# A change to a kernel

A Trainium2 kernel in raw Bass. Each change is traced through the code before it is run; then its result is given, and at the end why.

## The inputs

From the reference program:

~~~python
kernel_name = 'mk_perceiver_d2_seqx_r8_75a08e'
~~~

The reference program's inputs, by name, type and shape:

~~~text
x: float32 [8, 32, 256]
ctx_2048: float32 [8, 512, 256]
mask_BxS2_bk0: bool [8, 512]
L0_xattn_ln_w: float32 [256]
L0_xattn_ln_b: float32 [256]
L0_xattn_wq: float32 [2048, 256]
L0_xattn_wq_scale: float32 []
L0_xattn_q_in_scale: float32 [256]
L0_xattn_wqx: float32 [2048, 256]
L0_xattn_wqx_scale: float32 []
L0_xattn_qx_in_scale: float32 [256]
L0_xattn_wk: float32 [1024, 256]
L0_xattn_wk_scale: float32 []
L0_xattn_k_in_scale: float32 [256]
L0_xattn_wv: float32 [1024, 256]
L0_xattn_wv_scale: float32 []
L0_xattn_v_in_scale: float32 [256]
L0_xattn_w_kv_x: float32 [2048, 256]
L0_xattn_qln_w: float32 [128]
L0_xattn_qln_b: float32 [128]
L0_xattn_kln_w: float32 [128]
L0_xattn_kln_b: float32 [128]
L0_xattn_qxln_w: float32 [128]
L0_xattn_qxln_b: float32 [128]
L0_xattn_kxln_w: float32 [128]
L0_xattn_kxln_b: float32 [128]
L0_xattn_wproj: float32 [256, 4096]
L0_xattn_proj_w_scale: float32 []
L0_xattn_proj_in_scale: float32 []
L0_xattn_proj_smooth: float32 [4096]
L0_attn_Wxproj: float32 [129, 256]
L0_attn_Winproj: float32 [64, 256]
L0_attn_Woutproj: float32 [256, 64]
L0_attn_conv_w: float32 [256, 1, 4]
L0_attn_conv_b: float32 [256]
L0_attn_A_log: float32 [64]
L0_attn_D: float32 [256]
L0_ffn_Wr: float32 [256, 8]
L0_ffn_Wg: float32 [8, 256, 256]
L0_ffn_Wu: float32 [8, 256, 256]
L0_ffn_Wd: float32 [8, 256, 256]
L1_attn_Wq: float32 [256, 256]
L1_attn_Wk: float32 [256, 64]
L1_attn_Wv: float32 [256, 64]
L1_attn_Wo: float32 [256, 256]
L1_ffn_lut: float32 [16]
L1_ffn_gate_idx: int32 [688, 256]
L1_ffn_up_idx: int32 [688, 256]
L1_ffn_down_idx: int32 [256, 688]
~~~

## The kernel

This version passes the check below. Parts that the changes do not touch are left out, as marked.

~~~python
from contextlib import ExitStack
import concourse.bass as bass
from concourse import mybir
fp32 = mybir.dt.float32
fp32r = mybir.dt.float32r
bf16 = mybir.dt.bfloat16
u16 = mybir.dt.uint16
u8 = mybir.dt.uint8
i32 = mybir.dt.int32
ALU = mybir.AluOpType
ACT = mybir.ActivationFunctionType
AX = mybir.AxisListType.X
DS = bass.DynSlice
B, S, C, NK = 8, 32, 256, 512
T = B * S
TT, CT, KT = T // 128, C // 128, NK // 128
G, HPG, D = 8, 2, 128
NH = G * HPG
NCH = 6
VARIANT = [0, 0, 1, 3, 3, 2]
SCALED = [0, 1, 3, 2]
EPS = 1e-5
SSM = 64
NE = 8
INTER, IPAD = 688, 768
IT = IPAD // 128
# ... lines 27 to 33 stand in the diff
                  ("kln_b", 1), ("qxln_w", 1), ("qxln_b", 1), ("kxln_w", 1), ("kxln_b", 1), ("smooth", 2 * NH),
                  ("conv_w", 4 * CT), ("conv_b", CT), ("ssm_d", CT), ("w_scale", 4), ("proj_w_scale", 1),
                  ("proj_in_scale", 1), ("lut", LUTN), ("a_log", 1)]:
    COL[_name] = slice(_n, _n + _w)
    _n += _w
NVEC = _n
CONST, _n = {}, 0
for _name, _w in [("ident", 128), ("ones", 128), ("center", 128), ("mixed", S), ("cos", S), ("sin", S), ("iota", LUTN)]:
    CONST[_name] = slice(_n, _n + _w)
    _n += _w
NCONST = _n
FRONT, LOOP, LAST, TAIL, LATE = range(5)
WORDS = [
    ("consts", NCONST, FRONT, LATE), ("vec", NVEC, FRONT, LATE), ("small", 960, FRONT, LATE),
# ... lines 48 to 51 left out
    ("sq", 512, FRONT, LAST), ("qfront", 1024, FRONT, LAST),
# ... lines 53 to 55 left out
    ("raw", 2 * TT * 1024, FRONT, FRONT), ("xs", 4 * CT * T, FRONT, FRONT), ("lnT", CT * T, FRONT, FRONT),
    ("kT", G * T, FRONT, FRONT), ("v", TT * 1024, FRONT, FRONT), ("attn", 4 * 512, FRONT, FRONT),
    ("s", 2 * KT * NK, LOOP, LAST, "wch"), ("catx", NH * T, LOOP, LAST, "zu"),
    ("px", CT * NH * 64, LOOP, LAST, "catc"), ("qtmp", 1280, LOOP, LAST, "catc"),
    ("vecs", 5 * NK, LOOP, LAST, "raw"), ("ctx_hi1", CT * NK, LOOP, LAST, "raw"),
    ("keys", B * KT * C, TAIL, LATE, "catc"),
    ("lutw", NLUT, LOOP, LATE, "xs"), ("luttmp", 3 * CT * IPAD, LOOP, LATE),
# ... lines 63 to 65 left out
    ("hpad", CT * B * (S + 3), TAIL, TAIL),
# ... lines 67 to 69 left out
    ("rotact", 4 * 1024, LATE, LATE), ("probs", 2 * TT * NK, LATE, LATE),
]
def place():
# ... lines 73 to 83 left out
    return at, max(p + w for p, w, _, _ in done)
# ... lines 85 to 97 left out
def build(nc, io, out):
    ctx = ExitStack()
    with ctx:
        at, words = place()
        size = {name: w for name, w, *_ in WORDS}
        size["A"], at["A"] = size["A_first"] + size["A_last"], at["A_first"]
        def tensor(name, dtype):
            with ExitStack() as stack:
                if at[name]:
                    stack.enter_context(nc.sbuf_tensor(f"below_{name}_{dtype}", [128, at[name]], fp32))
                return stack.enter_context(nc.sbuf_tensor(f"{name}_{dtype}", [128, size[name]], dtype))
        tensors = {(name, fp32): tensor(name, fp32) for name in size}
        for name in ("wkc", "wkT", "ctx_hi0", "ctx_hi1", "ctxT_ring", "A_hi", "A", "catx", "A_first", "beta", "gu_a", "gu_b", "gu_hi", "hT_hi",
# ... lines 111 to 113 left out
        def sem(name):
            return ctx.enter_context(nc.semaphore(name))
        def buf(name, *dims, skip=0, dtype=fp32):
            n = 1
            for d in dims:
                n *= d
            wide = {fp32: 1, fp32r: 1, i32: 1, bf16: 2, u8: 4}[dtype]
            v = tensors[name, dtype if dtype == fp32r else fp32][:, skip:skip + -(-n // wide)]
            if dtype not in (fp32, fp32r):
                v = v.bitcast(dtype)
            if len(dims) == 2:
                return v.rearrange("p (a b) -> p a b", a=dims[0])
            if len(dims) == 3:
                return v.rearrange("p (a b c) -> p a b c", a=dims[0], b=dims[1])
            return v
        def bank(n, *dims):
            v = PS[:, n * 512:(n + 1) * 512]
            if len(dims) == 2:
                return v[:, 0:dims[0] * dims[1]].rearrange("p (a b) -> p a b", a=dims[0])
            if len(dims) == 3:
                return v[:, 0:dims[0] * dims[1] * dims[2]].rearrange("p (a b c) -> p a b c", a=dims[0], b=dims[1])
            return v
        consts, vec = buf("consts", NCONST), buf("vec", NVEC)
        def const(name):
            return consts[:, CONST[name]]
        def col(name, i=0):
            return vec[:, COL[name].start + i:COL[name].start + i + 1]
        ident, ones = const("ident"), const("ones")
        _at = [0]
        def small(*dims):
# ... lines 144 to 146 left out
            v = buf("small", *dims, skip=_at[0])
# ... lines 148 to 169 left out
        h, hT = buf("h", TT, C), buf("hT", CT, T)
        ld_const, ld_x, ld_wkn, ld_wkT, ld_wvT = (sem(n) for n in ("ld_const", "ld_x", "ld_wkn", "ld_wkT", "ld_wvT"))
        ld_chunk = [sem("ld_chunk0"), sem("ld_chunk1")]
        ld_wpc, ld_wpx = sem("ld_wpc"), sem("ld_wpx")
        ld_idx = [sem("ld_idx0"), sem("ld_idx1"), sem("ld_idx2")]
# ... lines 175 to 180 stand in the diff
        wpx_hi_ready, wpx_split = sem("wpx_hi_ready"), sem("wpx_split")
        wk_hi_ready, wk_split = sem("wk_hi_ready"), sem("wk_split")
        ctx_hi_ready, ctx_split, A_hi_ready, A_split = (sem(n) for n in ("ctx_hi_ready", "ctx_split", "A_hi_ready",
                                                                         "A_split"))
        z_act, deviations, y_core = (sem(n) for n in ("z_act", "deviations", "y_core"))
        xs_ready, wk_centered, bk_ready = sem("xs_ready"), sem("wk_centered"), sem("bk_ready")
        proj_full, proj_read = sem("proj_full"), sem("proj_read")
        z_ready = sem("z_ready")
        ring_full = sem("ring_full")
        ring_read = {"act": sem("ring_read_act"), "dve": sem("ring_read_dve")}
        shifted_core, exp_core, weights_core = (sem(n) for n in ("shifted_core", "exp_core", "weights_core"))
        core_full, core_added = sem("core_full"), sem("core_added")
        eps_ready, loop_over = sem("eps_ready"), sem("loop_over")
        ld_ctxT, ld_ctx = [sem("ld_ctxT0"), sem("ld_ctxT1")], [sem("ld_ctx0"), sem("ld_ctx1")]
        kx_full, sq_ready, krstd_ready, krs_ready, beta_turned = (sem(n) for n in ("kx_full", "sq_ready", "krstd_ready",
                                                                                   "krs_ready", "beta_turned"))
        st_full, scaled, sum_read, mxf_ready, tr_full, m_ready, mb_full = (sem(n) for n in (
            "st_full", "scaled", "sum_read", "mxf_ready", "tr_full", "m_ready", "mb_full"))
        shifted, p_ready, psum_ready, sum_full, r_ready, pctx, px_ready = (sem(n) for n in (
            "shifted", "p_ready", "psum_ready", "sum_full", "r_ready", "pctx", "px_ready"))
        v_full, v_read, catx_ready, proj_out = (sem(n) for n in ("v_full", "v_read", "catx_ready", "proj_out"))
        idx_ready, bits_ready, lut_leaf, lut_term = (sem(n) for n in ("idx_ready", "bits_ready", "lut_leaf", "lut_term"))
        lut_added = [sem("lut_added0"), sem("lut_added1"), sem("lut_added2")]
        def chunk_reads(n, q):
            return 4 * (n - (n > 2)) + q + 1
        class Steps:
# ... lines 207 to 215 left out
            def over(self, turns):
                assert self.k == self.per, self.k
                self.base, self.k = self.start + turns * self.per, 0
# ... lines 219 to 233 left out
        def act_rstd(act, step, n, k, src=None, scale=1.0):
            act.wait_ge(ln_var, k + 1)
            step(nc.scalar.activation(rs0[:, 0:n], mv[:, 0:n, 1] if src is None else src, ACT.Ln, scale=scale, bias=eps))
            nc.scalar.activation(rs0[:, 0:n], rs0[:, 0:n], ACT.Exp, scale=-0.5).then_inc(ln_rstd, 1)
        y_bf = buf("qfront", 1024, dtype=bf16)
# ... lines 239 to 251 stand in the diff
        wch = [buf("wch", CT, 1024), buf("wch", CT, 1024, skip=2048)]
        wpc = buf("zu", NH, C)
        raw = [buf("raw", TT, 1024), buf("raw", TT, 1024, skip=2048)]
        RAW_SLOT = {0: 0, 1: 1, 2: 0, 3: 1, 4: 0}
        lnT, xs = buf("lnT", CT, T), buf("xs", 4, CT, T)
        zlnT, kT, v = buf("zu", 8, T), buf("kT", G, T), buf("v", TT, 1024)
        zq = [zlnT, buf("xs", 8, T)]
        at_s = [buf("attn", 16, 32, skip=1024 * n) for n in range(2)]
        at_p = [buf("attn", 16, 32, skip=1024 * n + 512) for n in range(2)]
        y_all = [buf("wch", 8, T, skip=2048 + 1024 * n, dtype=bf16) for n in range(2)]
# ... lines 262 to 264 left out
        A = buf("A", B, CT, NH * S)
        beta = buf("beta", 4, T)
        ctxT = [buf("ctxT_ring", CT, NK), buf("ctxT_ring", CT, NK, skip=CT * NK)]
        keysr = [buf("ctx_ring", KT, C), buf("ctx_ring", KT, C, skip=KT * C)]
        sS = [buf("s", KT, NK), buf("s", KT, NK, skip=KT * NK)]
        sq = buf("sq", 1024, dtype=bf16)
        mx, nm, R = buf("vecs", 512), buf("vecs", 512, skip=512), buf("vecs", 512, skip=1024)
        ps2 = buf("vecs", 2, 512, skip=1536)
        px = buf("px", CT, NH, 64)
        catx = buf("catx", NH, T, dtype=fp32r)
# ... lines 275 to 284 left out
        ctx_lo = [buf("ctxT_ring", CT, NK, skip=k * CT * NK, dtype=fp32r) for k in range(2)]
        A_hi = buf("A_hi", CT, NK, dtype=fp32r)
        A_lo = buf("A", B, CT, NH * S, dtype=fp32r)
# ... lines 288 to 290 left out
        busy = consts[:, 0:256].bitcast(bf16)
        def keep_clock(n, nb):
            for _ in range(n):
                nc.tensor.matmul(bank(nb), busy[:, 0:128], busy, start=True, stop=True)
        def loop_pe(pe, turn, mix_core, scores_core):
            def step(b, k, pair=None, prev=True, more=True, late_pair=None):
                scores(b, k)
                if prev:
                    mix(b - 1, 1 - k, 0)
                maxima(b)
                if prev:
                    mix(b - 1, 1 - k, 1)
                    total(b - 1)
                spread(b)
                if pair is not None:
                    values(pair, 0)
                    values(pair, 1)
                if late_pair is not None:
                    keys(b + 1, 1 - k, range(2))
                    values(late_pair, 0)
                    values(late_pair, 1)
                    keys(b + 1, 1 - k, range(2, KT))
                elif more:
                    keys(b + 1, 1 - k)
# ... lines 315 to 336 left out
            def keys(b, k, tiles=range(KT)):
                pe.wait_ge(ctx_split, b + 1)
                for t in tiles:
                    n = 4 * b + t
                    for hf in range(2):
                        if not (isinstance(b, int) and n == 0):
                            pe.wait_ge(sq_ready, 2 * n + hf - 1)
                        last = product(bank(hf), k, t, wk_hi[:, :, hf * 512:hf * 512 + 512],
                                       wk_lo[:, :, hf * 512:hf * 512 + 512])
# ... lines 346 to 360 left out
            def spread(b):
                pe.wait_ge(m_ready, b + 1)
                for j in range(4):
                    last = nc.tensor.transpose(bank(4, 4, 128)[:, j, :], mshift[:, j:j + 1].broadcast_to([128, 128]), ident)
# ... lines 365 to 379 left out
            def project_core(parts):
# ... lines 381 to 383 left out
                for part in parts:
                    pe.wait_ge(catc_ready, part + 1)
# ... lines 386 to 391 left out
            def project_out(j, heads, after):
                pe.wait_ge(catx_ready, after)
                for i in heads:
                    if j == 0 and i % 4 == 0:
                        pe.wait_ge(wpx_split, i // 4 + 1)
                    cat = catx[:, i, j * 128:j * 128 + 128]
# ... lines 398 to 401 left out
            def values(p, hf):
                if hf == 0:
# ... lines 404 to 407 left out
                for g in range(4 * hf, 4 * hf + 4):
                    for c in range(CT):
                        last = nc.tensor.matmul(bank(3 if hf else 7)[:, (g % 4) * 128:(g % 4 + 1) * 128],
# ... lines 411 to 436 left out
            def values_of(k, nb, groups):
                for g in groups:
                    for c in range(CT):
                        last = nc.tensor.matmul(bank(nb)[:, g * 64:(g + 1) * 64], wvT[:, c, g * D:(g + 1) * D],
                                                px[:, c, 2 * g:2 * g + 2, k * S:(k + 1) * S],
# ... lines 442 to 453 left out
            for hf in range(2):
                pe.wait_ge(px_ready, 16 + hf)
                values_of(1, 7 if hf else 3, range(4 * hf, 4 * hf + 4))
# ... lines 457 to 462 left out
        def loop_act(act, self_step, read_queries, core_exponentials, smooth):
# ... lines 464 to 466 left out
            def squares(b, k, t):
# ... lines 468 to 470 left out
                for hf in range(2):
                    act.wait_ge(kx_full, 2 * n + hf + 1)
                    if not (isinstance(b, int) and n == 0):
                        act.wait_ge(sq_ready, 2 * n + hf - 1)
                    for g in range(4):
                        last = nc.scalar.activation(sq[:, (4 * hf + g) * D:(4 * hf + g + 1) * D],
                                                    bank(hf)[:, g * D:(g + 1) * D], ACT.Square,
                                                    accum_out=ssq[:, k, t, 4 * hf + g:4 * hf + g + 1])
# ... lines 479 to 485 left out
            def step(b, k, prev=True, more=True, next_context=True):
                if more:
                    split_A(act, b + 1)
                if b:
                    for m in range(3):
                        leaf(act, b - 1, m)
                if prev:
                    inverse(b - 1)
                if next_context:
                    split_context(b + 2, k)
                if more:
                    for t in range(KT):
                        squares(b + 1, 1 - k, t)
                    key_rstd(b + 1, 1 - k)
                exponentials(b, k)
# ... lines 501 to 534 left out
        def leaf(act, k, m):
# ... lines 536 to 541 left out
            nc.scalar.activation(lutt[:, m, :], low_bit[:, m, :], ACT.Identity, scale=lut_gap[:, k:k + 1],
                                 bias=col("lut", 2 * k)).then_inc(lut_leaf, 1)
# ... lines 544 to 560 left out
        def lo_of_A(dve, b):
            dve.wait_ge(A_hi_ready, b + 1)
            nc.vector.tensor_tensor(A_lo[:, b, :, :], A[:, b, :, :], A_hi, ALU.subtract).then_inc(A_split, 1)
        def lo_of_context(dve, b, k):
            dve.wait_ge(ctx_hi_ready, b + 1)
            nc.vector.tensor_tensor(ctx_lo[k], ctxT[k], ctx_hi[k], ALU.subtract).then_inc(ctx_split, 1)
        def loop_dve(dve, self_step, quantize_core):
            def score_tiles(b, k):
                for t in range(KT):
# ... lines 570 to 573 left out
                    nc.vector.tensor_tensor(sS[k][:, t, :].rearrange("p (g q) -> p g q", g=G), score_bank(b, t, G, 64),
                                            krs[:, k, t, :].unsqueeze(2).broadcast_to([128, G, 64]), ALU.mult)\
# ... lines 576 to 583 left out
            def split_weights():
                for i in range(4):
                    dve.wait_ge(wpx_hi_ready, i + 1)
                    nc.vector.tensor_tensor(wpx_lo[:, 4 * i:4 * i + 4, :], wpx[:, 4 * i:4 * i + 4, :],
                                            wpx_hi[:, 4 * i:4 * i + 4, :], ALU.subtract).then_inc(wpx_split, 1)
            def step(b, k, pair=None, next_context=True, late_pair=None):
                score_tiles(b, k)
                lo_of_A(dve, b + 1)
                sums(b - 1, 1 - k)
                maxima(b)
                term(dve, b - 1, 0)
                shift(b, k)
                normalise(b - 1, 1 - k)
                if pair is not None:
                    read_values(pair, 0)
                    quantize_values(pair, 0)
                if next_context:
                    lo_of_context(dve, b + 2, k)
                if b == 4:
                    split_weights()
                term(dve, b - 1, 1)
                if pair is not None:
                    read_values(pair, 1)
                    quantize_values(pair, 1)
                term(dve, b - 1, 2)
                if late_pair is not None:
                    for hf in range(2):
                        read_values(late_pair, hf)
                        quantize_values(late_pair, hf)
                key_scale(b + 1, 1 - k)
# ... lines 614 to 636 left out
            def turn_beta():
                dve.wait_ge(catc_ready, 2)
# ... lines 639 to 656 left out
            def maxima(b):
# ... lines 658 to 660 left out
                nc.vector.tensor_tensor(mshift, mbeta, offset[:, b, :], ALU.subtract).then_inc(m_ready, 1)
            def shift(b, k):
                dve.wait_ge(mb_full, b + 1)
                nc.vector.tensor_tensor(sS[k], sS[k], bank(4).unsqueeze(1).broadcast_to([128, KT, 512]), ALU.subtract)\
                    .then_inc(shifted, 1)
            def normalise(b, k):
# ... lines 667 to 670 left out
                dve.wait_ge(pctx, 2 * b + 2)
                if k == 0 and not (isinstance(b, int) and b == 0):
                    dve.wait_ge(v_full, b)
                for c in range(CT):
                    nc.vector.tensor_tensor(px[:, c, :, k * S:(k + 1) * S], bank(5 + c, NH, S),
# ... lines 676 to 681 stand in the diff
                                        .broadcast_to([128, 8, 64]), ALU.mult).then_inc(v_read, 1)
            def quantize_values(p, hf):
                heads = slice(8 * hf, 8 * hf + 8)
                dve.wait_ge(v_read, 2 * p + hf + 2)
                self_step(nc.vector.tensor_scalar(y_q, y_q, FP8_MAX, -FP8_MAX, ALU.min, ALU.max))
                dst = catx[:, heads, DS(2 * S * p, 2 * S)]
                self_step(nc.vector.tensor_scalar(e_q.bitcast(u16), y_q.bitcast(u16), 0x7F80,
# ... lines 689 to 696 stand in the diff
            first_step()
            dve.wait_ge(bits_ready, 3)
            step(1, 1)
            step(2, 0)
            step(3, 1, pair=0)
            step(4, 0)
            step(5, 1, pair=1)
            step(6, 0, next_context=False, late_pair=2)
            score_tiles(7, 1)
            sums(6, 0)
            maxima(7)
            shift(7, 1)
            normalise(6, 0)
# ... lines 710 to 725 stand in the diff
            dve.wait_ge(r_ready, 8)
            self_step(nc.vector.scalar_tensor_tensor(nm, bank(2), -1.0, R, ALU.mult, ALU.mult))
            self_step(nc.vector.scalar_tensor_tensor(R, nm, 2.0, R, ALU.add, ALU.mult))
            dve.wait_ge(pctx, 15)
            nc.vector.tensor_tensor(px[:, 0, :, S:2 * S], bank(5, NH, S), R.rearrange("p (a q) -> p a q", a=NH),
# ... lines 731 to 734 left out
            for hf in range(2):
                heads = slice(8 * hf, 8 * hf + 8)
                nc.vector.tensor_tensor(px[:, 1, heads, S:2 * S], bank(6, NH, S)[:, heads, :],
                                        R.rearrange("p (a q) -> p a q", a=NH)[:, heads, :], ALU.mult).then_inc(px_ready, 1)
            term(dve, LUT_STEPS, 2)
            for hf in range(2):
                dve.wait_ge(v_full, 8 + hf)
                quantize_heads(7, 7 if hf else 3, slice(8 * hf, 8 * hf + 8))
                if hf == 0:
# ... lines 744 to 746 left out
            dve.wait_ge(catx_ready, 9)
# ... lines 748 to 750 left out
        def ssm(*dims):
# ... lines 752 to 754 left out
            view = buf("moe", *dims, skip=o_[0])
            o_[0] += n
            return view
        w_ssm, w_ssmo = buf("ssmw", CT, 4 * SSM), buf("ssmw", C, skip=4 * CT * SSM)[0:SSM, :]
        hpad, xc, diagD = buf("hpad", CT, B, S + 3), ssm(CT, T), ssm(CT, 128)
        sx, sy, sz, su, sa = (ssm(T)[0:SSM, :] for _ in range(5))
        wr = buf("ssmw", CT, NE, skip=4 * CT * SSM + C)
        assert o_[0] <= 2 * 2 * CT * T, o_
        wgu = [buf(name, 2, CT * C, skip=2 * k * CT * C) for name in ("gu_a", "gu_b") for k in range(2)]
        wdn = buf("down", NE, CT * C)
        wgu_lo = [buf(name, 2, CT * C, skip=2 * k * CT * C, dtype=fp32r) for name in ("gu_a", "gu_b") for k in range(2)]
        wgu_hi = [buf("gu_hi", 2, CT * C, skip=2 * k * CT * C, dtype=fp32r) for k in range(2)]
        hT_hi, hT_lo = buf("hT_hi", CT, T, dtype=fp32r), buf("hT_lo", CT, T, dtype=fp32r)
        hT_hi_ready, hT_split, gu_hi_ready, gu_split = (sem(n) for n in (
            "hT_hi_ready", "hT_split", "gu_hi_ready", "gu_split"))
        sg = [buf("moe", CT, T, skip=2 * k * CT * T) for k in range(2)]
        am = [buf("moe", CT, T, skip=(2 * k + 1) * CT * T) for k in range(2)]
        mask = buf("mask", TT, NK)
        negm = buf("mask", TT, NK, skip=TT * NK)
# ... lines 774 to 776 left out
        pT = buf("probs", TT, KT * 128, skip=TT * NK)
        r_ = [0]
        def rot(*dims):
            n = 1
            for d in dims:
                n *= d
            view = buf("rot", *dims, skip=r_[0])
            r_[0] += n
            return view
# ... lines 786 to 791 stand in the diff
        oT = buf("probs", 2, T, skip=1024)
        sgf, hm = buf("ffn", IT, T), buf("ffn", IT, T, skip=IT * T)
        ld_w = {n: sem("ld_" + n) for n in ("ssm", "keysT", "keys", "mask", "rot")}
        ld_e, ld_down = [sem(f"ld_experts{n}") for n in range(4)], sem("ld_down")
        first_ready, x_ready, turned, hT_ready, diag_d, hpad_zero = (sem(n) for n in (
            "first_ready", "x_ready", "turned", "hT_ready", "diag_d", "hpad_zero"))
        ssm_p, conv_ready, ssm_x, soft_in, soft_out, decay, hm_ready, ssm_out_full = (sem(n) for n in (
            "ssm_p", "conv_ready", "ssm_x", "soft_in", "soft_out", "decay", "hm_ready", "ssm_out_full"))
        route_full, gap_ready, gap_exp, gu_full, silu_ready, act_ready, down_full, moe_added = (sem(n) for n in (
            "route_full", "gap_ready", "gap_exp", "gu_full", "silu_ready", "act_ready", "down_full", "moe_added"))
        mask_ready, sc_full, sc_shift, sc_exp, pt_full, pt_ready, read_full = (sem(n) for n in (
            "mask_ready", "sc_full", "sc_shift", "sc_exp", "pt_full", "pt_ready", "read_full"))
        qkv_full, rot_ready, v_ready, rsc_full, rsc_shift, rsc_exp, rp_ready, rmix_full, oT_ready, wo_full = (
            sem(n) for n in ("qkv_full", "rot_ready", "v_ready", "rsc_full", "rsc_shift", "rsc_exp", "rp_ready",
                             "rmix_full", "oT_ready", "wo_full"))
        ffn_full, ffn_silu, ffn_ready, ffn_out, stored = (sem(n) for n in (
            "ffn_full", "ffn_silu", "ffn_ready", "ffn_out", "stored"))
        oT_ready_act, pt_ready_act = sem("oT_ready_act"), sem("pt_ready_act")
# ... lines 810 to 817 left out
        TURNED = {(1, 0): 5, (1, 1): 6, (2, 0): 6, (2, 1): 3, (3, 0): 2, (3, 1): 3, (4, 0): 4, (4, 1): 5, (5, 0): 1, (5, 1): 1}
        SCORED, PROBED, READ, KEYED, ASKED, VALUED = (6, 7), (0, 1), (2, 3), (6, 1), (7, 2), (0, 3)
# ... lines 820 to 822 left out
        def tail_sync(sp):
# ... lines 824 to 833 left out
            for j in range(TT):
                for b4 in range(4):
                    sp.dma_start(mask_raw[32 * b4:32 * b4 + 32, j, :],
                                 io["mask"][4 * j + b4:4 * j + b4 + 1, :].broadcast_to([32, NK // 4])).then_inc(ld_w["mask"], 16)
# ... lines 838 to 855 left out
        def tail_pe(pe):
            def turn_half(k, j):
                pe.wait_ge(ln_done, 2 * k + j)
                for c in range(CT):
                    last = nc.tensor.transpose(bank(TURNED[k, j], CT, 128)[:, c, :], h[:, j, c * 128:c * 128 + 128], ident)
                last.then_inc(turned, 1)
            turn_half(1, 0)
            keep_clock(8, 7)
# ... lines 864 to 866 left out
            for i in (2, 0, 1):
                o = bank(2 + i // 2)[0:SSM, (i % 2) * T:(i % 2) * T + T]
                for c in range(CT):
                    last = nc.tensor.matmul(o, w_ssm[:, c, i * SSM:(i + 1) * SSM], hpad[:, c, :, 3:S + 3],
# ... lines 871 to 889 left out
            keep_clock(11, 6)
# ... lines 891 to 950 left out
            def read_scores(j):
                pe.wait_ge(hT_ready, 4 + j)
                for c in range(CT):
                    for b in range(4 * j, 4 * j + 4):
                        q0 = 32 * (b % 4)
                        last = nc.tensor.matmul(bank(SCORED[j])[q0:q0 + 32, :], hT[:, c, b * S:b * S + S], keysT_all[:, c, b, :],
# ... lines 957 to 983 left out
            def rotary_inputs(j):
                t = slice(128 * j, 128 * j + 128)
                pe.wait_ge(hT_ready, 6 + j)
                for a in range(2):
                    for c in range(CT):
                        last = nc.tensor.matmul(bank(KEYED[j], 4, 128)[:, a, :], wk_r[:, a * CT + c, :], hT[:, c, t],
                                                start=c == 0, stop=c == CT - 1)
                last.then_inc(qkv_full, 1)
                for a in range(4):
                    for c in range(CT):
                        last = nc.tensor.matmul(bank(ASKED[j], 4, 128)[:, a, :], wq_r[:, c, a * 128:(a + 1) * 128],
# ... lines 995 to 1000 left out
            def rotary_scores(j):
                pe.wait_ge(rot_ready, j + 1)
                if j:
                    pe.wait_ge(rsc_shift, 1)
                for g in range(4):
                    for b in range(4 * j, 4 * j + 4):
                        q0 = 32 * (b % 4)
                        last = nc.tensor.matmul(bank(4 + g)[q0:q0 + 32, 0:128],
                                                kr[32 * g:32 * g + 32, b * S:b * S + S],
                                                qr[32 * g:32 * g + 32, :, b * S:b * S + S], start=True, stop=True)
# ... lines 1011 to 1039 left out
            keep_clock(8, 2)
# ... lines 1041 to 1080 left out
        def tail_act(act, step):
# ... lines 1082 to 1087 left out
            for c in range(CT):
                last = nc.scalar.activation(diagD[:, c, :], ident, ACT.Copy, scale=col("ssm_d", c))
            last.then_inc(diag_d, 1)
            first_rstd(1)
            step(nc.scalar.activation(negA[0:SSM, :], col("a_log")[0:SSM, :], ACT.Exp))
# ... lines 1093 to 1145 left out
            def turn_heads(j):
                act.wait_ge(rmix_full, j + 1)
                for b4 in range(4):
                    last = nc.scalar.copy(oT[:, :, 128 * j + 32 * b4:128 * j + 32 * b4 + 32], bank(MIXED[j][b4], 8, 2, S)[:, 0])
# ... lines 1150 to 1187 left out
        def tail_dve(dve, step):
            def norm():
                dve.wait_ge(x_ready, XC["ssm"])
                stats(dve, step, TT, [x[:, j, :] for j in range(TT)], 8)
                for j in range(TT):
                    nc.vector.tensor_scalar(h[:, j, :], x[:, j, :], mv[:, j, 0:1], rs[:, j:j + 1],
                                            ALU.subtract, ALU.mult).then_inc(ln_done, 1)
# ... lines 1195 to 1198 left out
                step(nc.vector.tensor_scalar(var[:, j:j + 1], mv[:, j, 1:2], EPS, None, ALU.add))
            def first_normal(j):
                dve.wait_ge(ln_rstd, 7 + j)
                newton(dve, step, rs[:, j:j + 1], rs0[:, j:j + 1], var[:, j:j + 1], nt[:, j:j + 1])
                nc.vector.tensor_scalar(h[:, j, :], x[:, j, :], mv[:, j, 0:1], rs[:, j:j + 1], ALU.subtract, ALU.mult)\
# ... lines 1204 to 1214 stand in the diff
            nc.vector.memset(hpad[:, :, :, 0:3], 0.0).then_inc(hpad_zero, 1)
            dve.wait_ge(first_ready, 1)
            first_stats(0)
            first_normal(0)
            dve.wait_ge(proj_out, 2)
# ... lines 1220 to 1231 left out
            for c in range(CT):
                last = nc.vector.tensor_scalar(xcv[:, c], hpad[:, c, :, 0:S], col("conv_w", 4 * c), col("conv_b", c),
                                               ALU.mult, ALU.add)
            step(last)
            for k in range(1, 4):
                for c in range(CT):
                    last = nc.vector.scalar_tensor_tensor(xcv[:, c], hpad[:, c, :, k:S + k], col("conv_w", 4 * c + k),
# ... lines 1239 to 1253 left out
            def lo_of_experts(e):
                dve.wait_ge(gu_hi_ready, e + 1)
                nc.vector.tensor_tensor(wgu_lo[e % 4], wgu[e % 4], wgu_hi[e % 2], ALU.subtract).then_inc(gu_split, 1)
# ... lines 1257 to 1262 left out
            for j in range(TT):
                t = slice(128 * j, 128 * j + 128)
                dve.wait_ge(hT_hi_ready, 1 + j)
                nc.vector.tensor_tensor(hT_lo[:, :, t], hT[:, :, t], hT_hi[:, :, t], ALU.subtract).then_inc(hT_split, 1)
            lo_of_experts(1)
            dve.wait_ge(route_full, 1)
            iota = const("iota")[:, 0:NE].unsqueeze(1).broadcast_to([128, TT, NE])
            step(nc.vector.tensor_scalar(iota8, iota, float(NE), None, ALU.add))
            step(nc.vector.tensor_copy(logit, bank(7, TT, NE)))
            def over(a):
                return a.unsqueeze(2).broadcast_to([128, TT, NE])
# ... lines 1274 to 1281 left out
            nc.vector.tensor_tensor(gate2[:, 1, :], top[:, 1, :], top[:, 0, :], ALU.subtract).then_inc(gap_ready, 1)
# ... lines 1283 to 1314 left out
            def half_normal(k, j):
                dve.wait_ge(ln_rstd, 2 * k + 4 + j)
                newton(dve, step, rs[:, j:j + 1], rs0[:, j:j + 1], var[:, j:j + 1], nt[:, j:j + 1])
                nc.vector.tensor_scalar(h[:, j, :], x[:, j, :], mv[:, j, 0:1], rs[:, j:j + 1], ALU.subtract, ALU.mult)\
                    .then_inc(ln_done, 1)
            def read_half(k, j):
                dve.wait_ge(turned, 2 * k - 1 + j)
                nc.vector.tensor_copy(hT[:, :, 128 * j:128 * j + 128], bank(TURNED[k, j], CT, 128)).then_inc(hT_ready, 1)
# ... lines 1323 to 1374 left out
            read_weights(1)
            half_normal(4, 0)
            read_half(4, 0)
            add_read(1)
            half_stats(4, 1)
            half_normal(4, 1)
# ... lines 1381 to 1400 stand in the diff
                src = PS[:, 2048:4096].rearrange("p (g q) -> p g q", g=4)[:, :, 0:128]
                step(nc.vector.transpose(rs_[:, m, :].rearrange("p (g a) q -> p g (a q)", g=4), src))
                step(nc.vector.tensor_reduce(amax[:, m], rs_[:, m, :], AX, ALU.max))
                nc.vector.tensor_tensor(rs_[:, m, :], rs_[:, m, :], amax[:, m].unsqueeze(2).broadcast_to([128, 16, 32]),
                                        ALU.subtract).then_inc(rsc_shift, 1)
            def rotary_sums(j):
# ... lines 1407 to 1410 left out
            def rotary_weights(j):
                m = slice(16 * j, 16 * j + 16)
                step(nc.vector.tensor_tensor(rp_[:, m, :], rs_[:, m, :], asum[:, m].unsqueeze(2)
                                             .broadcast_to([128, 16, 32]), ALU.mult))
# ... lines 1415 to 1454 left out
        def _(sp):
            sp.dma_start(x, io["x"]).then_inc(ld_x, 16)
            sp.dma_start(vec, io["vectors"]).then_inc(ld_vec, 16)
            sp.dma_start(consts, io["consts"]).then_inc(ld_const, 16)
# ... lines 1459 to 1493 left out
        @block.tensor
        def _(pe):
            def ring(name, i=0):
                u = RING_AT[name] + i
                if u >= 4:
# ... lines 1499 to 1512 stand in the diff
                for q in quarters:
                    j, hf = q // 2, q % 2
                    if n == 0 and q == 3:
                        pe.wait_ge(lnT_kept, 1)
                    if n == 3:
# ... lines 1518 to 1520 left out
                    for c in range(CT):
                        last = nc.tensor.matmul(bank(q), xs[:, VARIANT[n], c, j * 128:j * 128 + 128],
                                                wch[n % 2][:, c, hf * 512:hf * 512 + 512],
# ... lines 1524 to 1582 left out
            for i in range(4):
                nc.tensor.matmul(bank(ring("center", i)), const("center"), wkn[:, i * 512:(i + 1) * 512],
# ... lines 1585 to 1602 left out
        def _(act):
# ... lines 1604 to 1606 left out
            def read_ring(name, i, dst, **kw):
                u = RING_AT[name] + i
                act.wait_ge(ring_full, u + 1)
                nc.scalar.activation(dst, bank(4 + u % 4, *dst.shape[1:]) if len(dst.shape) > 2 else bank(4 + u % 4),
                                     ACT.Copy, **kw).then_inc(ring_read["act"], 1)
            def read_chunk(n, quarters=range(4)):
                for q in quarters:
                    j, hf = q // 2, q % 2
# ... lines 1615 to 1619 left out
                    dst = v if n == 5 else raw[RAW_SLOT[n]]
                    nc.scalar.activation(dst[:, j, hf * 512:hf * 512 + 512], bank(q), ACT.Copy,
                                         scale=col("w_scale", VARIANT[n])).then_inc(proj_read, 1)
            def read_beta(n):
                read_ring(f"beta{n}", 0, beta[:, 2 * n:2 * n + 2, :])
            def read_products(n, items):
                for i in items:
# ... lines 1627 to 1629 left out
                    nc.scalar.activation(A[:, :, c, h0 * S:(h0 + 2) * S].rearrange("p b (h s) -> p b h s", h=2),
                                         bank(4 + u % 4, 2, B, S).rearrange("p h b s -> p b h s"), ACT.Copy)\
# ... lines 1632 to 1641 left out
            def read_turn(n, dst, w, b):
                for i in range(4):
                    act.wait_ge(ring_full, RING_AT[f"turn{n}"] + i + 1)
                    src = bank(4 + (RING_AT[f"turn{n}"] + i) % 4, 2, T)
                    nc.scalar.activation(dst[:, 2 * i:2 * i + 2, :], src, ACT.Identity, scale=col(w), bias=col(b))\
# ... lines 1647 to 1653 left out
            for i in range(4):
                read_ring("center", i, wkc[:, 2 * i:2 * i + 2, :], scale=col("kxln_w"))
# ... lines 1656 to 1700 left out
                        last.then_inc(y_core, 1)
                act.wait_ge(y_core, 2 * n + 2)
                nc.scalar.activation(nt[:, 31:32], nt[:, 0:1], ACT.Copy).then_inc(ring_read["act"], 4)
            loop_act(act, step, read_queries, core_exponentials, smooth)
            tail_act(act, step)
# ... lines 1706 to 1711 stand in the diff
            tail_pool(pool, step)
        @block.vector
        def _(dve):
            step = Steps(dve, dve_step)
            dve.wait_ge(ld_x, 16)
# ... lines 1717 to 1727 left out
            for j in range(TT):
                last = nc.vector.tensor_scalar(h0[:, j, :], x[:, j, :], mv[:, j, 0:1], rs[:, j:j + 1],
                                               ALU.subtract, ALU.mult)
            last.then_inc(ln_done, 1)
            dve.wait_ge(ld_vec, 16)
            step(nc.vector.reciprocal(inv_scale, vec[:, COL["in_scale"]]))
            by_variant = inv_scale.rearrange("p (n c) -> p n c", n=4)
            for name, folded in (("ln_w", in_gain), ("ln_b", in_bias)):
                last = nc.vector.tensor_tensor(folded.rearrange("p (n c) -> p n c", n=4), by_variant,
                                               vec[:, COL[name]].unsqueeze(1).broadcast_to([128, 4, CT]), ALU.mult)
            step(last)
            def scaled_input(n, turned):
                yv = y_bf[:, 0:CT * T].rearrange("p (c t) -> p c t", c=CT)
                for c in range(CT):
                    i = n * CT + c
                    last = nc.vector.tensor_scalar(yv[:, c, :], turned[:, c, :], in_gain[:, i:i + 1],
                                                   in_bias[:, i:i + 1], ALU.mult, ALU.add)
                if n == 0:
                    last.then_inc(x_read, 1)
                    dve.wait_ge(x_read, 1)
# ... lines 1748 to 1756 stand in the diff
            key_heads = wkT.rearrange("p c (g d) -> p (c g) d", g=G)
            key_means = amax[:, 0:CT * G]
            def key_weight_means():
                dve.wait_ge(ld_wkT, 16)
                step(nc.vector.tensor_reduce(key_means, key_heads, AX, ALU.add))
                step(nc.vector.tensor_scalar(key_means, key_means, 1.0 / D, None, ALU.mult))
            def center_key_weights():
                nc.vector.tensor_tensor(key_heads, key_heads, key_means.unsqueeze(2).broadcast_to([128, CT * G, D]),
                                        ALU.subtract).then_inc(wk_centered, 1)
            def read_chunk(n, quarters):
                if n == 2:
                    dve.wait_ge(ring_full, RING_AT["turn0"] + 4)
                dst = v if n == 5 else raw[RAW_SLOT[n]]
                for q in quarters:
                    j, hf = q // 2, q % 2
                    dve.wait_ge(proj_full, 4 * n + q + 1)
                    nc.vector.tensor_scalar(dst[:, j, hf * 512:hf * 512 + 512], bank(q),
                                            col("w_scale", VARIANT[n]), None, ALU.mult).then_inc(chunk_read, 1)
# ... lines 1775 to 1784 left out
            def head_variances(n):
                k = ZORDER.index(n)
                step(nc.vector.tensor_tensor(mv[:, :, 0], st[:, :, 1], st[:, :, 4], ALU.add))
                step(nc.vector.tensor_tensor(mv[:, :, 1], st[:, :, 1], st[:, :, 4], ALU.subtract))
# ... lines 1789 to 1814 left out
            step(nc.vector.tensor_tensor(lut_gap, table[:, :, 1], table[:, :, 0], ALU.subtract))
            step(nc.vector.tensor_tensor(pscale, col("proj_w_scale"), col("proj_in_scale"), ALU.mult))
            nc.vector.tensor_copy(bk, col("kxln_b").broadcast_to([128, 32])).then_inc(bk_ready, 1)
# ... lines 1818 to 1839 left out
            nc.vector.tensor_tensor(wk_lo, wkT, wk_hi, ALU.subtract).then_inc(wk_split, 1)
# ... lines 1841 to 1845 left out
            def core_scores(low):
# ... lines 1847 to 1856 left out
                nc.vector.tensor_tensor(at_s[low], at_s[low], amax[:, 0:16].unsqueeze(2).broadcast_to([128, 16, 32]),
                                        ALU.subtract).then_inc(shifted_core, 1)
            def core_weights(low):
                dve.wait_ge(exp_core, low + 1)
                step(nc.vector.tensor_reduce(asum[:, 0:16], at_p[low], AX, ALU.add))
                step(nc.vector.reciprocal(asum[:, 0:16], asum[:, 0:16]))
                step(nc.vector.tensor_tensor(at_p[low], at_p[low], asum[:, 0:16].unsqueeze(2)
                                             .broadcast_to([128, 16, 32]), ALU.mult))
                nc.vector.transpose(at_s[low].rearrange("p a q -> p (a q)"), at_p[low].rearrange("p a q -> p (a q)"))\
# ... lines 1866 to 1871 stand in the diff
            core_scores(0)
            lo_of_A(dve, 0)
            core_weights(0)
            core_scores(1)
            core_weights(1)
            loop_dve(dve, step, quantize_core)
            tail_dve(dve, step)
def kernel(**inputs):
# ... lines 1880 to 1895 left out
    for n in ("wqx_scale", "wk_scale", "wv_scale", "wq_scale", "proj_w_scale", "proj_in_scale"):
        cols += [np.broadcast_to(a[X + n].reshape(1, 1), (128, 1))]
    cols += [np.broadcast_to(a["L1_ffn_lut"].reshape(1, LUTN), (128, LUTN))]
# ... lines 1899 to 1903 left out
    ang = (np.arange(S, dtype=f32)[None, :] * np.where(d < 8, inv.astype(f32)[np.minimum(d // 2, 3)], 0)[:, None]).astype(f32)
    cos, sin = np.cos(ang), np.sin(ang)
    sin = sin * np.where(d % 2 == 0, -1.0, 1.0)[:, None]
    mixed = np.where((np.arange(128) % 32 < 16)[:, None], cos, sin)
    consts = np.ascontiguousarray(np.concatenate([
        np.eye(128), np.ones((128, 128)), np.eye(128) - 1.0 / D, mixed, cos, sin,
        np.broadcast_to(np.arange(LUTN)[None, :], (128, LUTN))], 1).astype(f32))
# ... lines 1911 to 1914 left out
    def heads(w, n):
# ... lines 1916 to 1921 left out
    wq, wk, wv = heads(a["L1_attn_Wq"], 4), heads(a["L1_attn_Wk"], 1), heads(a["L1_attn_Wv"], 1)
# ... lines 1923 to 1929 left out
    wx = np.concatenate([wx[:, :2 * SSM], np.broadcast_to(wx[:, 2 * SSM:], (C, SSM)), a[M + "Winproj"].T], 1)
    mask = a["mask_BxS2_bk0"].view(np.int32)
    arrays = {
        "consts": consts, "vectors": vectors, "x": tiles(a["x"].reshape(T, C)),
# ... lines 1934 to 1955 left out
    return r.results[0]["out_x"].transpose(1, 0, 2).reshape(B, S, C)
~~~

## The check

Each version is built for the chip and then run in the instruction-level simulator with its race detector on. The run must end, and the outputs must be finite and agree with the reference within bounds. A version can fail by a data race, a semaphore race, a deadlock, NaN or inf, wrong values, a read of memory that it has not written, or a refusal by the build. The simulator fills memory that was never written with NaN and refuses most reads of bytes that still belong to an earlier tile.

## Change 1, to the kernel above

~~~diff
--- before.py
+++ after.py
@@ -27,7 +27,7 @@
 LUTN = 16
 NLUT = 3 * CT * IPAD
 FP8_MAX = 448.0
-ROUND = 1.5 * 2.0 ** 20
+ROUND = 1.5 * 2.0 ** 4
 FP8_MIN_NORMAL = 2.0 ** -6
 COL, _n = {}, 0
 for _name, _w in [("ln_w", CT), ("ln_b", CT), ("in_scale", 4 * CT), ("qln_w", 1), ("qln_b", 1), ("kln_w", 1),
@@ -175,6 +175,7 @@
         dve_step, act_step, pool_step = sem("dve_step"), sem("act_step"), sem("pool_step")
         ln_var, ln_rstd, ln_done = sem("ln_var"), sem("ln_rstd"), sem("ln_done")
         low_full, low_read = sem("low_full"), sem("low_read")
+        warm_ready = sem("warm_ready")
         ld_vec, x_turned, x_read, lnT_kept, chunk_read = (sem(n) for n in ("ld_vec", "x_turned", "x_read", "lnT_kept",
                                                                          "chunk_read"))
         catc_ready = sem("catc_ready")
@@ -239,13 +240,12 @@
         m_bf = buf("qfront", 1024, skip=512, dtype=bf16)
         catc_flat = [buf("catc", 4 * T, skip=4 * T * n) for n in range(4)]
         y_q, e_q, m_q = (buf("qtmp", 512, skip=256 * i, dtype=bf16) for i in range(3))
-        t_q = buf("qtmp", 512, skip=768)
         def round_fp8(step, n, dst):
             step(nc.vector.tensor_scalar(m_bf[:, 0:n].bitcast(u16), y_bf[:, 0:n].bitcast(u16), 0x7F80, None,
                                          ALU.bitwise_and))
             step(nc.vector.tensor_scalar(m_bf[:, 0:n], m_bf[:, 0:n], FP8_MIN_NORMAL, ROUND, ALU.max, ALU.mult))
-            step(nc.vector.tensor_tensor(dst, y_bf[:, 0:n], m_bf[:, 0:n], ALU.add))
-            return nc.vector.tensor_tensor(dst, dst, m_bf[:, 0:n], ALU.subtract)
+            step(nc.vector.tensor_tensor(y_bf[:, 0:n], y_bf[:, 0:n], m_bf[:, 0:n], ALU.add))
+            return nc.vector.tensor_tensor(dst, y_bf[:, 0:n], m_bf[:, 0:n], ALU.subtract)
         wkn = buf("raw", G * C, skip=2048)
         wkc = buf("zu", G, C, skip=8 * T)
         wkT, wvT = buf("wkT", CT, G * D), buf("wvT", CT, G * D)
@@ -676,6 +676,8 @@
                                             R.rearrange("p (a q) -> p a q", a=NH), ALU.mult).then_inc(px_ready, 1)
             def read_values(p, hf):
                 dve.wait_ge(v_full, 2 * p + hf + 1)
+                if p or hf:
+                    dve.wait_ge(catx_ready, 2 * p + hf)
                 src = bank(3 if hf else 7, 8, 64)
                 y = y_q.rearrange("p (a q) -> p a q", a=8)
                 nc.vector.tensor_tensor(y, src, inv_smooth[:, NH + 8 * hf:NH + 8 * hf + 8].unsqueeze(2)
@@ -689,8 +691,8 @@
                                                   None, ALU.bitwise_and))
                 self_step(nc.vector.tensor_scalar(m_q, e_q, FP8_MIN_NORMAL, ROUND, ALU.max,
                                                   ALU.mult))
-                self_step(nc.vector.tensor_tensor(t_q, y_q, m_q, ALU.add))
-                nc.vector.tensor_tensor(dst, t_q.rearrange("p (a q) -> p a q", a=8),
+                self_step(nc.vector.tensor_tensor(y_q, y_q, m_q, ALU.add))
+                nc.vector.tensor_tensor(dst, y_q.rearrange("p (a q) -> p a q", a=8),
                                         m_q.rearrange("p (a q) -> p a q", a=8), ALU.subtract)\
                     .then_inc(catx_ready, 1)
             nc.vector.memset(nt[:, 29:30], 0.0).then_inc(v_read, 1)
@@ -710,16 +712,17 @@
             sums(7, 1)
             dve.wait_ge(core_added, 1)
             def quantize_heads(b, nb, heads):
+                dve.wait_ge(catx_ready, 6 if b == 6 else 7 + heads.start // 8)
                 n = heads.stop - heads.start
-                y, e, m, t = (v[:, 0:n * S] for v in (y_q, e_q, m_q, t_q))
+                y, e, m = (v[:, 0:n * S] for v in (y_q, e_q, m_q))
                 self_step(nc.vector.tensor_tensor(y.rearrange("p (a q) -> p a q", a=n), bank(nb, NH, S)[:, heads, :],
                                                   inv_smooth[:, NH + heads.start:NH + heads.stop].unsqueeze(2)
                                                   .broadcast_to([128, n, S]), ALU.mult))
                 self_step(nc.vector.tensor_scalar(y, y, FP8_MAX, -FP8_MAX, ALU.min, ALU.max))
                 self_step(nc.vector.tensor_scalar(e.bitcast(u16), y.bitcast(u16), 0x7F80, None, ALU.bitwise_and))
                 self_step(nc.vector.tensor_scalar(m, e, FP8_MIN_NORMAL, ROUND, ALU.max, ALU.mult))
-                self_step(nc.vector.tensor_tensor(t, y, m, ALU.add))
-                nc.vector.tensor_tensor(catx[:, heads, b * S:(b + 1) * S], t.rearrange("p (a q) -> p a q", a=n),
+                self_step(nc.vector.tensor_tensor(y, y, m, ALU.add))
+                nc.vector.tensor_tensor(catx[:, heads, b * S:(b + 1) * S], y.rearrange("p (a q) -> p a q", a=n),
                                         m.rearrange("p (a q) -> p a q", a=n), ALU.subtract).then_inc(catx_ready, 1)
             term(dve, LUT_STEPS, 0)
             term(dve, LUT_STEPS, 1)
@@ -786,6 +789,7 @@
         wq_r, wk_r, wv_r, wo_r = rot(CT, 512), rot(2 * CT, 128), rot(CT, 256), rot(2, C)
         qr = buf("rotact", 4, T)
         kr, kt2 = buf("rotact", T, skip=2048), buf("rotact", T, skip=2304)
+        kr_kt2 = buf("rotact", 2, T, skip=2048)
         vr = buf("rotact", TT, 256, skip=2560)
         rs_ = buf("probs", 32, 32)
         rp_ = buf("rotact", 32, 32, skip=3072)
@@ -1204,11 +1208,7 @@
                     .then_inc(ln_done, 1)
             def pad_half(j):
                 dve.wait_ge(turned, j + 1)
-                o = bank(TURNED[1, j], CT, 128)
-                for c in range(CT):
-                    last = nc.vector.tensor_copy(hpad[:, c, 4 * j:4 * j + 4, 3:S + 3],
-                                                 o[:, c, :].rearrange("p (b s) -> p b s", b=4))
-                return last
+                return nc.vector.tensor_copy(hpad[:, :, 4 * j:4 * j + 4, 3:S + 3], bank(TURNED[1, j], CT, 4, S))
             def read_turned(j):
                 dve.wait_ge(turned, 3 + j)
                 nc.vector.tensor_copy(hT[:, :, j * 128:j * 128 + 128], bank(TURNED[2, j], CT, 128)).then_inc(hT_ready, 1)
@@ -1381,20 +1381,17 @@
             def rotate_keys(j):
                 t = slice(128 * j, 128 * j + 128)
                 dve.wait_ge(qkv_full, 3 * j + 1)
-                k1, k2 = (v[:, t].rearrange("p (b s) -> p b s", b=4) for v in (kr, kt2))
-                o1, o2 = (bank(KEYED[j], 4, 4, S)[:, a] for a in range(2))
-                cos, sin = (const(name).unsqueeze(1).broadcast_to([128, 4, S]) for name in ("cos", "sin"))
-                nc.vector.tensor_tensor(k1, o1, cos, ALU.mult)
-                step(nc.vector.tensor_tensor(k2, o2, sin, ALU.mult))
+                both = kr_kt2[:, :, t].rearrange("p a (b s) -> p a b s", b=4)
+                turns = consts[:, CONST["cos"].start:CONST["sin"].stop].rearrange("p (a s) -> p a s", a=2)
+                step(nc.vector.tensor_tensor(both, bank(KEYED[j], 4, 4, S)[:, 0:2],
+                                             turns.unsqueeze(2).broadcast_to([128, 2, 4, S]), ALU.mult))
                 nc.vector.tensor_tensor(kr[:, t], kr[:, t], kt2[:, t], ALU.add)
             def rotate_queries(j):
                 t = slice(128 * j, 128 * j + 128)
-                mixed = const("mixed").unsqueeze(1).broadcast_to([128, 4, S])
+                mixed = const("mixed").unsqueeze(1).unsqueeze(1).broadcast_to([128, 4, 4, S])
                 dve.wait_ge(qkv_full, 3 * j + 2)
-                for a in range(4):
-                    last = nc.vector.tensor_tensor(qr[:, a, t].rearrange("p (b s) -> p b s", b=4),
-                                                   bank(ASKED[j], 4, 4, S)[:, a], mixed, ALU.mult)
-                last.then_inc(rot_ready, 1)
+                nc.vector.tensor_tensor(qr[:, :, t].rearrange("p a (b s) -> p a b s", b=4), bank(ASKED[j], 4, 4, S),
+                                        mixed, ALU.mult).then_inc(rot_ready, 1)
             def rotary_shift(j):
                 m = slice(16 * j, 16 * j + 16)
                 dve.wait_ge(rsc_full, j + 1)
@@ -1499,14 +1496,17 @@
                     who = RING_OWNER[u - 4]
                     pe.wait_ge(ring_read[who], reads(who, u - 3))
                 return 4 + u % 4
+            pe.wait_ge(warm_ready, 1)
+            for _ in range(14):
+                nc.tensor.matmul(bank(0), sq[:, 0:128], sq[:, 0:512], start=True, stop=True)
             pe.wait_ge(ld_const, 16)
-            keep_clock(2, 0)
             pe.wait_ge(ln_done, 1)
             o = bank(3, CT, T)
             for i in range(4):
                 j, c = i // CT, i % CT
                 last = nc.tensor.transpose(o[:, c, j * 128:j * 128 + 128], raw[0][:, j, c * 128:c * 128 + 128], ident)
             last.then_inc(x_turned, 1)
+            keep_clock(3, 0)
             def project(n, quarters=range(4)):
                 pe.wait_ge(xs_ready, SCALED.index(VARIANT[n]) + 1)
                 pe.wait_ge(ld_chunk[n % 2], 16 * (n // 2 + 1))
@@ -1706,6 +1706,7 @@
         @block.gpsimd
         def _(pool):
             step = Steps(pool, pool_step)
+            nc.gpsimd.memset(buf("sq", 256), 0.0).then_inc(warm_ready, 1)
             step(nc.gpsimd.memset(eps, EPS))
             nc.gpsimd.memset(eps_twice, EPS * EPS).then_inc(eps_ready, 1)
             loop_pool(pool, step)
@@ -1748,9 +1749,9 @@
                 else:
                     step(last)
                 step(nc.vector.tensor_scalar(y_bf[:, 0:CT * T], y_bf[:, 0:CT * T], FP8_MAX, -FP8_MAX, ALU.min, ALU.max))
-                step(round_fp8(step, CT * T, xs[:, n].rearrange("p c t -> p (c t)")))
+                step(round_fp8(step, CT * T, y_bf[:, 0:CT * T]))
                 for c in range(CT):
-                    last = nc.vector.tensor_scalar(xs[:, n, c, :], xs[:, n, c, :], col("in_scale", n * CT + c), None,
+                    last = nc.vector.tensor_scalar(xs[:, n, c, :], yv[:, c, :], col("in_scale", n * CT + c), None,
                                                    ALU.mult)
                 last.then_inc(xs_ready, 1)
                 dve.wait_ge(xs_ready, SCALED.index(n) + 1)
@@ -1866,6 +1867,8 @@
                     .then_inc(weights_core, 1)
             def quantize_core(n):
                 dve.wait_ge(y_core, n + 1)
+                if n:
+                    dve.wait_ge(catc_ready, n)
                 y4 = y_all[n // 2][:, 4 * (n % 2):4 * (n % 2) + 4, :].rearrange("p a t -> p (a t)")
                 step(nc.vector.tensor_scalar(y_bf, y4, FP8_MAX, -FP8_MAX, ALU.min, ALU.max))
                 round_fp8(step, 4 * T, catc_flat[n]).then_inc(catc_ready, 1)
~~~

### Trace

1. The hunks in order:
- `ROUND` goes from 1.5·2^20 to 1.5·2^4.
- A semaphore `warm_ready` is added.
- `t_q` is removed. `round_fp8` now puts its sum in `y_bf` (bf16, in `qfront`).
- `read_values` gains a wait on `catx_ready`.
- `quantize_values` puts its sum in `y_q`.
- `quantize_heads` gains a wait and also uses `y`.
- `kr_kt2` is a new view of `rotact`.
- `pad_half` becomes one copy of [128, 2, 4, 32].
- `rotate_keys` and `rotate_queries` become one multiply each.
- PE gets 14 matmuls on `sq` into bank 0, `keep_clock(2, 0)` is removed, and `keep_clock(3, 0)` is added behind the transposes.
- Pool gets a memset of `sq`.
- `scaled_input` rounds within `y_bf`.
- `quantize_core` gains a wait on `catc_ready`.

2. Arithmetic of `ROUND`. With e the exponent of y, m = 24·2^e. This is 1.5 times a power of two, so it is exact in bf16. Since |y| < 2^(e+1), the sum lies between 22·2^e and 26·2^e, inside the binade that starts at 16·2^e. bf16 has 7 fraction bits, so its spacing there is 2^(e+4-7) = 2^(e-3). The old constant in fp32 gave 2^(e+20-23) = 2^(e-3), the same grid. Ties also agree, because 24·8 = 192 is even, as the old multiple was.

3. Does the fp32 sum round twice? For normal y the lowest bit is 2^(e-7), far above fp32 spacing 2^(e-19), so the first sum is exact. Below 2^-6, m is pinned at 24·2^-6 and fp32 spacing is 2^-25. A y near the half step 2^-10 has its lowest bit at 2^-17 or 2^-18, exact again. The subtraction of two bf16 values gives a multiple of 2^(e-3) of at most four bits, exact in bf16 too, which `scaled_input` needs. Values agree with the old ones.

4. `scaled_input`. `step(round_fp8(step, CT * T, y_bf[:, 0:CT * T]))` ends before `xs[:, n, c, :]` is computed from `yv`, a view of the same 512 bf16 elements. The new question is whether turn n+1 overwrites `y_bf` while those multiplies read it. The line `dve.wait_ge(xs_ready, SCALED.index(n) + 1)` follows them: n=0 waits 1, n=1 waits 2, n=3 waits 3, n=2 waits 4. The increment rides on the last multiply, and the Trainium skill's PSUM page states that the VectorE queue is strict FIFO. That overwrite is ordered. `xs` merely receives fewer writes.

5. `quantize_core`. The final subtract now reads `y_bf`, and the next call's clamp writes it. `if n: dve.wait_ge(catc_ready, n)`: n=1 waits 1, n=2 waits 2, n=3 waits 3, each reached by the previous call's `.then_inc(catc_ready, 1)`. For n=0 the prior reader is the last `scaled_input`, closed in step 4. A wait on a past increment of the same queue cannot deadlock. `m_bf` is rewritten only after the stepped clamp.

6. `read_values(p, hf)`. The previous reader of `y_q` is the subtract that increments `catx_ready`. At step(3): (0,0) has no wait, (0,1) waits 1. At step(5): (1,0) waits 2, (1,1) waits 3. At step(6) with `late_pair=2`: waits 4 and 5. The values are exactly the number of earlier `quantize_values` calls, so they are both sufficient and reachable. The final count is 6.

7. `quantize_heads`. For b=7 the waits are 7 and 8. The b=6 call is in lines left out. `v_full` waits of 8 and 9 at b=7 after six from the pairs leave one step for b=6, and 16 heads × 32 = 512 fits `y_q`. The closing `dve.wait_ge(catx_ready, 9)` agrees: 6 + 1 + 2. So b=6 waits 6, hf=0 waits 7, hf=1 waits 8, each already promised by earlier instructions on the queue. A b=6 call split in two would contradict that 9.

8. Operands of the in-place add: `y_q` and `m_q` are both bf16 in SBUF on 128 partitions, same start partition. Output and first input coincide exactly. `tensor_tensor` has only 1× and 2×_1P modes, so the split-half overlap problem of the two-port modes does not arise. The final writes go to `catx` (fp32r) and `catc`, as before. No printed line uses `t_q` outside the removed places.

9. Warm-up. Pool runs `memset(buf("sq", 256), 0.0).then_inc(warm_ready, 1)`: 256 words, 1024 bytes per partition. PE reads `sq[:, 0:512]` in bf16, also 1024 bytes, after `pe.wait_ge(warm_ready, 1)`. All bytes are written, and Pool waits for nothing first. `WORDS` gives `sq` the lifetime FRONT to LAST, so no sharing in the front phase. Could ACT overwrite `sq` while PE still reads it? `squares` waits `kx_full`, which PE signals far later, and matmuls complete in program order. Front uses of `sq` in the left-out lines cannot be traced.

10. Bank 0: 14 warm matmuls, then `keep_clock(3, 0)`, then `project` with its own writes of `bank(q)`. All are on PE before any `proj_full`, so no reader can touch bank 0. Transposes use bank 3, which DVE reads while PE is in bank 0: a different bank. `busy` is read after `ld_const`, as required.

11. `pad_half`. `bank(TURNED[1, j], CT, 4, S)` covers 256 columns at c·128 + b·32 + s, the old order. The destination `hpad[:, :, 4j:4j+4, 3:35]` has free steps 280, 35, 1. Three free dimensions, one instruction, one PSUM input. The returned instruction takes the caller's increment.

12. `rotate_keys`. `kr` is at 2048 and `kt2` at 2304 = 2048 + T, so `kr_kt2` is exactly the pair and stays short of `vr` at 2560. `turns` spans cos then sin, adjacent in `CONST`, giving [128, 2, 32] expanded to [128, 2, 4, 32] with steps 32, 0, 1. That pairs a=0 with cos, a=1 with sin. `tensor_tensor` takes 3-D patterns by the Trainium skill's page on scalar operands; partitions travel in a separate channel count by its SBUF page, so three free dimensions fit. The add follows a `step`.

13. `rotate_queries`. `qr[:, :, t]` is [128, 4, 128] split to [128, 4, 4, 32]; the bank is 512 contiguous columns; `mixed` has steps 0, 0, 1. One increment of `rot_ready` per j remains. j=1 writes columns 128 to 255 of each a, disjoint from PE's j=0 reads.

14. Balance. One more semaphore is small growth. Each newly prolonged read of `y_bf` or `y_q` is covered by a wait with a matching count, new or already there. The riskiest access is the next write of `y_q` against the subtract still reading it, closed by `dve.wait_ge(catx_ready, 2 * p + hf)` and its counterpart in `quantize_heads`. Left-out uses of `ROUND` or `sq` are the residual risk. The forecast is a pass.

Verdict before the run: it passes the check (chance of passing: 88 in 100).

### Result

The version passed the check. It also gave the right result on a Trainium2 chip.

## Why change 1 passed

A near version failed with a data race:

~~~text
RaceCondition: Single-core race (core 0)
WRITE(qfront_dt.float32) without proper synchronization with prior op READ(qfront_dt.float32) which is DVE instruction #293, but this WRITE is only synchronized with DVE instructions through #292.
Prior Instruction I-3624 : DVE TensorTensor wait:S[dve_step]>=109 out=[dt.float32@catc_dt.float32_set+2048:[[4096, 128], [1, 1024]]] in=[dt.bfloat16@qfront_dt.float32_set:[[2048, 128], [1, 1024]], dt.bfloat16@qfront_dt.float32_set+1024:[[2048, 128], [1, 1024]]] op=AluOpType.subtract  update:S[catc_ready]++1
[cut]
~~~

From that version to this one:

~~~diff
--- before.py
+++ after.py
@@ -677,4 +677,6 @@
             def read_values(p, hf):
                 dve.wait_ge(v_full, 2 * p + hf + 1)
+                if p or hf:
+                    dve.wait_ge(catx_ready, 2 * p + hf)
                 src = bank(3 if hf else 7, 8, 64)
                 y = y_q.rearrange("p (a q) -> p a q", a=8)
@@ -711,4 +713,5 @@
             dve.wait_ge(core_added, 1)
             def quantize_heads(b, nb, heads):
+                dve.wait_ge(catx_ready, 6 if b == 6 else 7 + heads.start // 8)
                 n = heads.stop - heads.start
                 y, e, m = (v[:, 0:n * S] for v in (y_q, e_q, m_q))
@@ -1865,4 +1868,6 @@
             def quantize_core(n):
                 dve.wait_ge(y_core, n + 1)
+                if n:
+                    dve.wait_ge(catc_ready, n)
                 y4 = y_all[n // 2][:, 4 * (n % 2):4 * (n % 2) + 4, :].rearrange("p a t -> p (a t)")
                 step(nc.vector.tensor_scalar(y_bf, y4, FP8_MAX, -FP8_MAX, ALU.min, ALU.max))
~~~

The riskiest point is buffer reuse after each rounding. In the kernel before the change, the closing subtract of `round_fp8` read `dst` and `m_bf`. The last reader of `y_bf` was the add, which sat under `step`. Now the sum stays in `y_bf`, and the closing subtract reads it. In `quantize_core` that subtract increments only `catc_ready`, so no `step` wait covers it until a later stepped instruction. The same holds for `y_q`, where the closing subtract increments `catx_ready`.

The near version differs only in lacking the waits. Its message names I-3624, a subtract reading `qfront` with `update:S[catc_ready]++1`. Its output offset of 2048 is `catc_flat[2]`, hence `quantize_core(2)`. The unordered write is not printed; it is likely the clamp into `y_bf` of `quantize_core(3)`. It was synchronized only through DVE instruction #292, while the reader is #293.

`if n: dve.wait_ge(catc_ready, n)` makes that call wait for 3, a count that includes the subtract of call 2. The `catx_ready` waits do the same for `y_q`; no run shows those two missing alone.

The rule comes from the message: queue position on DVE does not order a write after an earlier read; a wait on that reader's increment does.

The trace in hindsight. The forecast was right. Steps 5 to 7 decided it: the new waits count exactly the subtracts that read `y_bf` and `y_q`. Recounted, `catc_ready` is waited at 1, 2, 3; `catx_ready` at 1 to 5 for the pairs, then 6, 7, 8, against six pair increments, one for b=6 and two for b=7.

The rounding grid 2^(e-3), the 1024 bytes of `sq` and the `hpad` steps 280, 35, 1 also hold.

Step 7's single b=6 call was inferred from left-out lines, and step 9 left the front uses of `sq` open. The pass settles both for the checker, and the right result on the chip agrees.

To carry over. When a temporary is dropped and its value kept in the source buffer, find the new last reader of that buffer and check that the next overwrite comes behind a wait that covers that reader, such as one on its own semaphore with a count that includes it, or behind an explicit drain, even on the same VectorE queue.
